# Layer-one halving width, per-block step order on the vector and tensor engines, and the tensor engine's prologue

A Trainium2 kernel in raw Bass, reviewed for correctness before it was run.

## The reference

~~~python
import numpy as np
import jax
import jax.numpy as jnp
def _softmax(x, axis=-1):
    return jax.nn.softmax(x, axis=axis)
def _gelu(x):
    return jax.nn.gelu(x, approximate=True)
def _silu(x):
    return jax.nn.silu(x)
def _sigmoid(x):
    return jax.nn.sigmoid(x)
def _layernorm(x, axis=-1, eps=1e-05):
    m = jnp.mean(x, axis=axis, keepdims=True)
    v = jnp.var(x, axis=axis, keepdims=True)
    return (x - m) / jnp.sqrt(v + eps)
def _scatter_add(tgt, idx, src, axis=0):
    return tgt.at[idx].add(src)
def _segment_sum(src, seg, n):
    return jax.ops.segment_sum(src, seg, n)
kernel_name = 'mk_gnn_resnorm_d1_gnn_r32_1c1727'
def setup_inputs(seed: int=0):
    np.random.seed(seed)
    _w = jnp.asarray
    def _rec_inputs():
        import jax
        import jax.numpy as jnp
        _gk = jax.random.key(seed)
        x = -0.001812 + 1 * jax.random.normal(jax.random.fold_in(_gk, 1), (3125, 32), jnp.float32)
        _s = jax.random.randint(jax.random.fold_in(_gk, 2), (25000,), 0, 3125, jnp.int32)
        _d = jax.random.randint(jax.random.fold_in(_gk, 3), (25000,), 0, 3125, jnp.int32)
        _loop = jnp.arange(3125, dtype=jnp.int32)
        src = jnp.concatenate([_s, _d, _loop])
        dst = jnp.concatenate([_d, _s, _loop])
        _o = jnp.argsort(dst, stable=True)
        src = src[_o]
        dst = dst[_o]
        edge_attr_10 = jax.random.uniform(jax.random.fold_in(_gk, 12), (53125, 10), jnp.float32, 0.0, 0.999998)
        edge_attr_3 = 0.00158508 + 0.999651 * jax.random.normal(jax.random.fold_in(_gk, 13), (53125, 3), jnp.float32)
        edge_weight = jax.random.uniform(jax.random.fold_in(_gk, 14), (53125,), jnp.float32, 0.0, 0.999997)
        return (x, src, dst, edge_attr_10, edge_attr_3, edge_weight)
    x, src, dst, edge_attr_10, edge_attr_3, edge_weight = _rec_inputs()
    def _L0_gnn_setup():
        import jax, jax.numpy as jnp
        import numpy as np
        SQRT3 = 3.0 ** 0.5
        def _mlp(emb, w1, w2):
            h = jax.nn.relu(emb @ w1 / jnp.sqrt(jnp.float32(w1.shape[0])))
            return h @ w2 / jnp.sqrt(jnp.float32(w2.shape[0]))
        key = jax.random.key(seed)
        ks = jax.random.split(key, 10)
        N, E = (10000, 5000)
        x = jax.random.normal(ks[0], (N, 32), jnp.float32)
        edge_src = jax.random.randint(ks[1], (E,), 0, N)
        edge_dst = jax.random.randint(ks[2], (E,), 0, N)
        edge_vec = jax.random.normal(ks[3], (E, 3), jnp.float32)
        emb = jax.random.uniform(ks[4], (E, 10), jnp.float32)
        norm = jax.random.uniform(ks[5], (E,), jnp.float32)
        fc1_w1 = jax.random.normal(ks[6], (10, 16), jnp.float32)
        fc1_w2 = jax.random.normal(ks[7], (16, 512), jnp.float32)
        fc2_w1 = jax.random.normal(ks[8], (10, 16), jnp.float32)
        fc2_w2 = jax.random.normal(ks[9], (16, 384), jnp.float32)
        return dict(x=x, edge_src=edge_src, edge_dst=edge_dst, edge_vec=edge_vec, emb=emb, norm=norm, num_nodes=N, fc1_w1=fc1_w1, fc1_w2=fc1_w2, fc2_w1=fc2_w1, fc2_w2=fc2_w2)
    _L0_gnn_all = _L0_gnn_setup()
    _L0_gnn_in = {k: v for k, v in _L0_gnn_all.items() if k in ('fc1_w1', 'fc1_w2', 'fc2_w1', 'fc2_w2')}
    del _L0_gnn_all
    return {'x': x, 'src': src, 'dst': dst, 'edge_attr_10': edge_attr_10, 'edge_attr_3': edge_attr_3, 'edge_weight': edge_weight, 'L0_gnn_fc1_w1': _L0_gnn_in['fc1_w1'], 'L0_gnn_fc1_w2': _L0_gnn_in['fc1_w2'], 'L0_gnn_fc2_w1': _L0_gnn_in['fc2_w1'], 'L0_gnn_fc2_w2': _L0_gnn_in['fc2_w2']}
def reference(x, src, dst, edge_attr_10, edge_attr_3, edge_weight, L0_gnn_fc1_w1, L0_gnn_fc1_w2, L0_gnn_fc2_w1, L0_gnn_fc2_w2):
    import jax
    import jax.numpy as jnp
    def _L0_gnn_ref(x, edge_src, edge_dst, edge_vec, emb, norm, num_nodes, fc1_w1, fc1_w2, fc2_w1, fc2_w2):
        import jax, jax.numpy as jnp
        import numpy as np
        SQRT3 = 3.0 ** 0.5
        def _mlp(emb, w1, w2):
            h = jax.nn.relu(emb @ w1 / jnp.sqrt(jnp.float32(w1.shape[0])))
            return h @ w2 / jnp.sqrt(jnp.float32(w2.shape[0]))
        E = edge_vec.shape[0]
        r = edge_vec / jnp.linalg.norm(edge_vec, axis=1, keepdims=True)
        sh1 = SQRT3 * r
        xs, xd = (x[edge_src], x[edge_dst])
        s1 = jnp.concatenate([xs[:, :8], xd[:, :8]], axis=1)
        v1 = jnp.concatenate([xs[:, 8:].reshape(E, 8, 3), xd[:, 8:].reshape(E, 8, 3)], axis=1)
        w = _mlp(emb, fc1_w1, fc1_w2)
        Wss = w[:, 0:128].reshape(E, 16, 8)
        Wvv = w[:, 128:256].reshape(E, 16, 8)
        Wsv = w[:, 256:384].reshape(E, 16, 8)
        Wvs = w[:, 384:512].reshape(E, 16, 8)
        a1 = 1.0 / jnp.sqrt(32.0)
        vdot1 = jnp.einsum('euk,ek->eu', v1, sh1) / SQRT3
        s_t = a1 * (jnp.einsum('eu,euw->ew', s1, Wss) + jnp.einsum('eu,euw->ew', vdot1, Wvv))
        v_t = a1 * (jnp.einsum('eu,euw->ew', s1, Wsv)[:, :, None] * sh1[:, None, :] + jnp.einsum('euk,euw->ewk', v1, Wvs))
        w2 = _mlp(emb, fc2_w1, fc2_w2)
        Ass = w2[:, 0:64].reshape(E, 8, 8)
        Avv = w2[:, 64:128].reshape(E, 8, 8)
        Bss = w2[:, 128:192].reshape(E, 8, 8)
        Bvv = w2[:, 192:256].reshape(E, 8, 8)
        Csv = w2[:, 256:320].reshape(E, 8, 8)
        Cvs = w2[:, 320:384].reshape(E, 8, 8)
        a2 = 1.0 / jnp.sqrt(16.0)
        vdot2 = jnp.einsum('euk,ek->eu', v_t, sh1) / SQRT3
        scal = a2 * (jnp.einsum('eu,euw->ew', s_t, Ass) + jnp.einsum('eu,euw->ew', vdot2, Avv))
        gates = a2 * (jnp.einsum('eu,euw->ew', s_t, Bss) + jnp.einsum('eu,euw->ew', vdot2, Bvv))
        vecs = a2 * (jnp.einsum('eu,euw->ew', s_t, Csv)[:, :, None] * sh1[:, None, :] + jnp.einsum('euk,euw->ewk', v_t, Cvs))
        edge_out = jnp.concatenate([jnp.tanh(scal), (vecs * jnp.tanh(gates)[:, :, None]).reshape(E, 24)], axis=1)
        edge_out = edge_out * norm[:, None]
        return jax.ops.segment_sum(edge_out, edge_dst, num_segments=num_nodes)
    x = _layernorm(x + _L0_gnn_ref(x, src, dst, edge_attr_3, edge_attr_10, edge_weight, 3125, L0_gnn_fc1_w1, L0_gnn_fc1_w2, L0_gnn_fc2_w1, L0_gnn_fc2_w2), axis=-1)
    return x
_drawn_inputs = setup_inputs
def setup_inputs(seed=0):
    import zlib
    import numpy as np
    out = dict(_drawn_inputs(seed))
    spreads = {}
    factors = {}
    for name, (base, spread) in spreads.items():
        noise = np.random.default_rng([zlib.crc32(name.encode()), seed]).standard_normal(out[name].shape)
        drawn = base * np.exp(spread * noise) if base else spread * noise
        out[name] = jnp.asarray(drawn.astype(out[name].dtype))
    for name, factor in factors.items():
        out[name] = (out[name] * factor).astype(out[name].dtype)
    return out
~~~

## The kernel before

This version passed the check below.

Parts that the change does not touch are left out, as marked.

~~~python
import math
from contextlib import ExitStack
import concourse.bass as bass
from concourse import mybir
F32 = mybir.dt.float32
BF16 = mybir.dt.bfloat16
I32 = mybir.dt.int32
ALU = mybir.AluOpType
ACT = mybir.ActivationFunctionType
AX = mybir.AxisListType
N = 3125
E = 53125
D = 32
P = 125
T = 5
BE = P * T
NB = E // BE
J = 16
W = 8
V1 = 16
V2 = 8
K1 = 6
K2 = 8
C1 = 4 * V1 * W
C2 = 6 * V2 * W
WIN = 64
HALF1 = 2
KS1 = K1 - 1
KS2 = K2 - 2
SLOTS = ((0, 0), (0, 1), (0, 2), (1, 0), (1, 1), (2, 0))
S = len(SLOTS)
NT = N // P
RING = 4
GROUPS = (((0, 2, 0), (2, 2, 2), (4, 1, 0)), ((0, 2, 2), (2, 2, 0), (4, 1, 2)))
NG = len(GROUPS[0])
SQRT3 = math.sqrt(3.0)
EPS = 1e-5
class Block:
    def __init__(self, turn, c):
        self.turn, self.c = turn, c
    def __add__(self, d):
        return Block(self.turn, self.c + d)
    def times(self, k, plus=0):
        if isinstance(self.turn, int):
            return k * (RING * self.turn + self.c) + plus
        return self.turn * (RING * k) + (k * self.c + plus)
    def turns(self, k, plus=0):
        return self.turn * k + (k * (self.c // RING) + plus)
    def pairs(self, k, plus=0):
        return self.turn * (RING // 2 * k) + (k * (self.c // 2) + plus)
    @property
    def known(self):
        return self.c if isinstance(self.turn, int) else min(max(self.c, RING), NB - RING)
    @property
    def real(self):
        return 0 <= self.c < NB or not isinstance(self.turn, int)
def program(nc, x, src, dst, emb, vec, weight, w11, w12, w21, w22, out):
    ctx = ExitStack()
    with ctx:
        def sb(name, shape, dt=F32):
            return ctx.enter_context(nc.sbuf_tensor(name, shape, dt))
        def sem(name):
            return ctx.enter_context(nc.semaphore(name))
        ident = sb("ident", [128, 128])
        iota_i = sb("iota_i", [P, P], I32)
        iota = sb("iota", [P, P])
        ones = sb("ones", [P, 1])
        slot_mask = sb("slot_mask", [S * J, 4])
        w2f = sb("w2f", [S * J, C1 + C2])
        w2part = [sb(f"w2part{n}", [S * J, C1 + C2], BF16) for n in range(3)]
        w2s = sb("w2s", [S * J, C1 + C2], BF16)
        w1bd = sb("w1bd", [T * 10, T, 2, J])
        ident_h = sb("ident_h", [P, P], BF16)
        rank_i = sb("rank_i", [WIN, 1], I32)
        rank = sb("rank", [WIN, 1])
        no_rows = sb("no_rows", [WIN, D])
        dst_b = sb("dst_b", [NB, BE], I32)
        dstf_b = sb("dstf_b", [NB, BE])
        wgt_b = sb("wgt_b", [NB, BE])
        n2_b = sb("n2_b", [NB, BE])
        nrm_b = sb("nrm_b", [NB, BE])
        inv_b = sb("inv_b", [NB, BE])
        place_b = sb("place_b", [NB, BE])
        ext = sb("ext", [NB, 4])
        misfits = sb("misfits", [1, 1], I32)
        bases = sb("bases", [1, NB], I32)
        geo_dram = nc.dram_tensor("geo_dram", (E, 5), F32, kind="Internal").ap()
        place_dram = nc.dram_tensor("place_dram", (E,), F32, kind="Internal").ap()
        x_dram = nc.dram_tensor("x_dram", (N + WIN, D), F32, kind="Internal").ap()
        src_r = [sb(f"src{n}", [P, T], I32) for n in range(RING)]
        dst_r = [sb(f"dst{n}", [P, T], I32) for n in range(RING)]
        emb_r = [sb(f"emb{n}", [P, T * 10]) for n in range(RING)]
        geo_r = [sb(f"geo{n}", [P, T, 5]) for n in range(RING)]
        x_r = [sb(f"x{n}", [P, T, 2, D]) for n in range(RING)]
        h_r = [sb(f"h{n}", [P, T, 2, J]) for n in range(2)]
        hp_r = [sb(f"hp{n}", [P, 2, T, S, J], BF16) for n in range(2)]
        ht_r = [[sb(f"ht{k}_{n}", [S * J, T * P], BF16) for n in range(2)] for k in range(2)]
        f1_r = [sb(f"f1_{n}", [P, T, K1, V1]) for n in range(2)]
        f2_r = [sb(f"f2_{n}", [P, T, K2, V2]) for n in range(2)]
        embt_r = [sb(f"embt{n}", [T * 10, P]) for n in range(2)]
        p1_r = [sb(f"p1_{n}", [P, T, K1, V1, W]) for n in range(2)]
        p2_r = [sb(f"p2_{n}", [P, T, K2, V2, W]) for n in range(2)]
        vec_b = p2_r[1][0:NB].rearrange("p t k u w -> p (t k u w)")[:, 0:3 * BE].rearrange("p (e k) -> p e k", k=3)
        geo_b = p1_r[1][0:NB].rearrange("p t k u w -> p (t k u w)")[:, 0:5 * BE].rearrange("p (e k) -> p e k", k=5)
        th_r = [sb(f"th{n}", [P, T, 2, W]) for n in range(2)]
        eo_r = [sb(f"eo{n}", [P, T, W + D]) for n in range(2)]
        oh_r = [sb(f"oh{n}", [P, T, WIN]) for n in range(2)]
        far = sb("far", [P, T, WIN])
        place_r = [sb(f"place{n}", [WIN, BE]) for n in range(2)]
        window_r = [sb(f"window{n}", [WIN, D]) for n in range(2)]
        far_t = sb("far_t", [WIN, T, P])
        oht_r = [sb(f"oht{n}", [WIN, T, P]) for n in range(2)]
        tmp1 = sb("tmp1", [P, T, 3, V1])
        tmp5 = sb("tmp5", [P, T, V1])
        tmp2 = sb("tmp2", [P, T, 3, W])
        tmp3 = sb("tmp3", [P, T, 3, W])
        tmp4 = sb("tmp4", [P, T, 3, W])
        acc = sb("acc", [D, N + WIN])
        eo_all = sb("eo_all", [P, NB, T * D])
        eo_s = sb("eo_s", [P, T, D])
        dst_all = sb("dst_all", [P, NB, T], I32)
        dst_w = sb("dst_w", [P, T])
# ... lines 123 to 126 left out
        ps = ctx.enter_context(nc.psum_tensor("ps", [128, 8, 512], F32))
        embt_ps = ps[0:T * 10, 6, 0:P]
        h_ps = ps[0:P, 6, 128:128 + T * 2 * J]
        rows_ps = ps[0:P, 6, 288:288 + T * D].rearrange("p (t d) -> p t d", t=T)
        ht_ps = ps[0:S * J, 7, :].bitcast(BF16)[:, 0:T * (P + 1)].rearrange("r (t e) -> r t e", t=T)[:, :, 0:P]
        node_ps = ps[0:D, 7, 384:384 + WIN]
        sum1 = ps[0:P, 4, 0:T * KS1 * W].rearrange("p (t g w) -> p t g w", t=T, g=KS1)
        sum2 = ps[0:P, 5, 0:T * KS2 * W].rearrange("p (t g w) -> p t g w", t=T, g=KS2)
        w1_loaded = sem("w1_loaded")
        w2_loaded = sem("w2_loaded")
# ... lines 137 to 153 left out
        geo_stored = sem("geo_stored")
        misfit_parts = sem("misfit_parts")
        misfit_sum = sem("misfit_sum")
        misfits_ready = sem("misfits_ready")
        idx_loaded = [sem(f"idx_loaded{n}") for n in range(RING)]
# ... lines 159 to 214 left out
        HEAD = 5
        TURNS = (NB - 2 - HEAD) // RING
# ... lines 217 to 227 left out
        def _(sp):
# ... lines 229 to 264 left out
            sp.dma_start(bases[:], dst.rearrange("(b e) -> e b", b=NB)[0:1, :],
                         allow_slow_non_contiguous=True).then_inc(bases_loaded, 16)
            sp.dma_start(wgt_b[:], weight.rearrange("(b e) -> b e", b=NB)).then_inc(weight_loaded, 16)
            for t in range(T):
# ... lines 269 to 318 left out
        def _(pool):
            nc.gpsimd.memset(w1bd[:].rearrange("r t n j -> r (t n j)"), 0.0).then_inc(zeroed, 1)
            nc.gpsimd.memset(no_rows[:], 0.0).then_inc(zeroed, 1)
            nc.gpsimd.memset(ones[:], 1.0).then_inc(pool_consts, 1)
            nc.gpsimd.iota(iota_i[:], pattern=[[1, P]], base=0, channel_multiplier=0).then_inc(pool_consts, 1)
            nc.gpsimd.iota(rank_i[:], pattern=[[0, 1]], base=0, channel_multiplier=1).then_inc(pool_consts, 1)
# ... lines 325 to 350 left out
            def f1_make(b):
# ... lines 352 to 358 left out
                nc.gpsimd.tensor_tensor(f1[:, :, 0, :], tmp5[:], tmp1[:, :, 2, :], ALU.add).then_inc(f1_made, 1)
            def h_rest(b, part):
                pool.wait_ge(part_ready[part], b.times(1, 1))
                slot = [n for n, (k, _) in enumerate(SLOTS) if k == part][0]
                h = h_r[b.c % 2][:]
                nc.gpsimd.tensor_tensor(h, h, hp_r[b.c % 2][:, :, :, slot, :].rearrange("p k t j -> p t k j"),
# ... lines 365 to 386 left out
            with pool.If(flag):
                run(True)
            with pool.Else():
                run(False)
        @block.scalar
        def _(act):
# ... lines 393 to 404 left out
            def f1_copies(b):
# ... lines 406 to 408 left out
                if b.known >= 2:
                    act.wait_ge(p1_done, b.times(2 * NG, -2 * NG))
                xs = x_r[n][:]
                for k, of in ((1, xs[:, :, :, 0:8]), (2, xs[:, :, :, 0:8])) + tuple(
                        (3 + k, xs[:, :, :, 8 + k:D:3]) for k in range(3)):
                    nc.scalar.copy(f1[:, :, k, :].rearrange("p t (h u) -> p t h u", h=2), of).then_inc(f1_copied, 1)
            def one_hot(b):
# ... lines 416 to 423 left out
                if b.known >= 2:
                    act.wait_ge(node_done, b.times(1, -1))
                nc.scalar.activation(oh_r[b.c % 2][:], far[:], ACT.Relu, scale=-1.0, bias=ones[:]).then_inc(oh_done, 1)
            def f2_copies(b):
                if b.known >= 2:
                    act.wait_ge(p2_done, b.times(2 * NG, -2 * NG))
                act.wait_ge(sum1_done, b.times(1, 1))
                nc.scalar.copy(f2_r[b.c % 2][:, :, 2:5, :],
# ... lines 432 to 437 left out
            def hidden(b):
# ... lines 439 to 441 left out
                nc.scalar.activation(h_r[b.c % 2][:].rearrange("p t n j -> p (t n j)"), h_ps, ACT.Relu,
                                     scale=1.0 / math.sqrt(10.0)).then_inc(h_ready, 1)
            def h_part(b, part):
                slots = [n for n, (k, _) in enumerate(SLOTS) if k == part]
                if part == 0:
                    act.wait_ge(h_ready, b.times(1, 1))
                    if b.known >= 2:
                        act.wait_ge(ht_done[1], b.times(1, -1))
                else:
                    act.wait_ge(rest_ready, b.times(2, part))
                hp, h = hp_r[b.c % 2], h_r[b.c % 2]
                for k in range(2):
                    last = nc.scalar.copy(hp[:, k, :, slots[0]:slots[-1] + 1, :],
                                          h[:, :, k, :].unsqueeze(2).to_broadcast([P, T, len(slots), J]))
                last.then_inc(part_ready[part], 1)
            def ht_copy(b, k):
                if b.known >= 2:
                    act.wait_ge((w1_done, w2_done)[k], b.times(NG, -NG))
                act.wait_ge(ht_done[k], b.times(1, 1))
                nc.scalar.copy(ht_r[k][b.c % 2][:].rearrange("r (t e) -> r t e", t=T), ht_ps).then_inc(ht_copied[k], 1)
# ... lines 462 to 466 left out
            def destination_hot(b):
# ... lines 468 to 474 left out
                if b.known >= 2:
                    act.wait_ge(rows_done, b.times(1, -1))
                nc.scalar.activation(oht_r[n][:], far_t[:], ACT.Relu, scale=-1.0, bias=ones[0:WIN, :]).then_inc(oht_done, 1)
            def rows_copy(b):
                act.wait_ge(rows_done, b.times(1, 1))
# ... lines 480 to 522 left out
        def _(dve):
# ... lines 524 to 542 left out
            dve.wait_ge(place_ready, 1)
            link(nc.vector.tensor_reduce(ext[:, 0:1], place_b[:], AX.X, ALU.max))
            link(nc.vector.tensor_reduce(ext[:, 1:2], place_b[:], AX.X, ALU.min))
            link(nc.vector.tensor_scalar(ext[:, 0:1], ext[:, 0:1], 0.0, None, ALU.is_gt))
            link(nc.vector.tensor_scalar(ext[:, 1:2], ext[:, 1:2], 1.0 - WIN, None, ALU.is_lt))
            nc.vector.tensor_tensor(ext[:, 2:3], ext[:, 0:1], ext[:, 1:2], ALU.add).then_inc(misfit_parts, 1)
            dve.wait_ge(misfit_sum, 1)
            nc.vector.tensor_copy(misfits[:], ps[0:1, 5, 0:1]).then_inc(misfits_ready, 1)
            dve.wait_ge(norm_ready, 1)
            link(nc.vector.reciprocal(inv_b[:], nrm_b[:]))
# ... lines 553 to 569 left out
            last.then_inc(w2_ready, 1)
            nc.vector.memset(acc[:], 0.0)
            def f2_make(b, part):
                f2, dirs = f2_r[b.c % 2], directions(b, W)
                if part == 0:
                    dve.wait_ge(f2_copied, b.times(1, 1))
                    nc.vector.tensor_tensor(tmp2[:], sum1[:, :, 1:2, :].to_broadcast([P, T, 3, W]), dirs,
                                            ALU.mult).then_inc(f2_step, 1)
                elif part == 1:
                    dve.wait_ge(f2_step, b.times(5, 1))
                    nc.vector.tensor_tensor(f2[:, :, 5:8, :], tmp2[:], sum1[:, :, 2:5, :], ALU.add).then_inc(f2_step, 1)
                elif part == 2:
                    dve.wait_ge(f2_step, b.times(5, 2))
                    nc.vector.tensor_tensor(tmp3[:], f2[:, :, 5:8, :], dirs, ALU.mult).then_inc(f2_step, 1)
                else:
                    dve.wait_ge(f2_step, b.times(5, 3))
                    for k in range(2):
                        nc.vector.tensor_reduce(f2[:, :, k, :], tmp3[:].rearrange("p t k u -> p t u k"), AX.X,
                                                ALU.add).then_inc(f2_step, 1)
            def times(wps, f, p):
                _, t, k, u, w = p.shape
                k_w = wps.shape[2]
                if k_w == k:
                    return nc.vector.tensor_tensor(p.rearrange("p t k u w -> p t (k u) w"),
                                                   wps.rearrange("p t k (u w) -> p t (k u) w", w=w),
                                                   f.rearrange("p t k u -> p t (k u)").unsqueeze(3).to_broadcast([P, t, k * u, w]),
                                                   ALU.mult)
                return nc.vector.tensor_tensor(p, wps.rearrange("p t k (u w) -> p t k u w", w=w).to_broadcast([P, t, k, u, w]),
                                               f.unsqueeze(4).to_broadcast([P, t, k, u, w]), ALU.mult)
            def products1(b, first, end):
                f1, p1 = f1_r[b.c % 2], p1_r[b.c % 2]
                dve.wait_ge(f1_made, b.times(1, 1))
                if b.known >= 2 and first == 0:
                    dve.wait_ge(sum1_done, b.times(1, -1))
                for n in range(first, end):
                    t, tiles, bank = GROUPS[0][n]
                    wps = ps[0:P, bank:bank + tiles, :].rearrange("p t (g v) -> p t g v", g=4)
                    dve.wait_ge(w1_done, b.times(NG, n + 1))
                    times(wps[:, :, 0:3], f1[:, t:t + tiles, 0:3], p1[:, t:t + tiles, 0:3]).then_inc(p1_done, 1)
                    times(wps[:, :, 3:4], f1[:, t:t + tiles, 3:6], p1[:, t:t + tiles, 3:6]).then_inc(p1_done, 1)
            def fold1(b):
                p1 = p1_r[b.c % 2]
                dve.wait_ge(p1_done, b.times(2 * NG, 2 * NG))
                vv, ss = (p1[:, :, k].rearrange("p t u w -> p t (u w)") for k in (0, 1))
                nc.vector.tensor_tensor(ss, ss, vv, ALU.add).then_inc(fold1_done, 1)
            def halve1(b):
                p1 = p1_r[b.c % 2]
                dve.wait_ge(fold1_done, b.times(1, 1))
                lo, hi = (p1[:, :, 1:K1, a:a + HALF1, :].rearrange("p t k u w -> p t k (u w)") for a in (0, V1 - HALF1))
                nc.vector.tensor_tensor(lo, lo, hi, ALU.add).then_inc(half1_done, 1)
            def products2(b, first, end):
                f2, p2 = f2_r[b.c % 2], p2_r[b.c % 2]
                if first == 0:
                    dve.wait_ge(f2_step, b.times(5, 5))
                    if b.known >= 2:
                        dve.wait_ge(sum2_done, b.times(1, -1))
                for n in range(first, end):
                    t, tiles, bank = GROUPS[1][n]
                    wps = ps[0:P, bank:bank + tiles, 0:C2].rearrange("p t (g v) -> p t g v", g=6)
                    dve.wait_ge(w2_done, b.times(NG, n + 1))
                    times(wps[:, :, 0:5], f2[:, t:t + tiles, 0:5], p2[:, t:t + tiles, 0:5]).then_inc(p2_done, 1)
                    times(wps[:, :, 5:6], f2[:, t:t + tiles, 5:8], p2[:, t:t + tiles, 5:8]).then_inc(p2_done, 1)
            def fold2(b):
                p2 = p2_r[b.c % 2]
                dve.wait_ge(p2_done, b.times(2 * NG, 2 * NG))
                vv, ss = (p2[:, :, k:k + 2].rearrange("p t k u w -> p t (k u w)") for k in (0, 2))
                nc.vector.tensor_tensor(ss, ss, vv, ALU.add).then_inc(fold2_done, 1)
            def output(b, part):
                eo, geo = eo_r[b.c % 2], geo_r[b.c % RING]
                if part == 0:
                    dve.wait_ge(tanh_done, b.times(1, 1))
                    nc.vector.tensor_tensor(tmp4[:], sum2[:, :, 2:3, :].to_broadcast([P, T, 3, W]), directions(b, W),
                                            ALU.mult).then_inc(out_step, 1)
                elif part == 1:
                    dve.wait_ge(out_step, b.times(3, 1))
                    nc.vector.tensor_tensor(tmp4[:], tmp4[:], sum2[:, :, 3:6, :], ALU.add).then_inc(out_step, 1)
                elif part == 2:
                    if b.known >= 2:
                        dve.wait_ge(node_done, b.times(1, -1))
                        dve.wait_ge(eo_kept[b.c % 2], b.pairs(16))
                    nc.vector.tensor_tensor(eo[:, :, 0:2 * W], th_r[b.c % 2][:].rearrange("p t k w -> p t (k w)"),
                                            geo[:, :, 4:5].to_broadcast([P, T, 2 * W]), ALU.mult).then_inc(out_step, 1)
                else:
                    dve.wait_ge(out_step, b.times(3, 3))
                    nc.vector.tensor_tensor(eo[:, :, 2 * W:].rearrange("p t (u k) -> p t k u", k=3), tmp4[:],
                                            eo[:, :, 0:W].unsqueeze(2).to_broadcast([P, T, 3, W]), ALU.mult).then_inc(eo_done, 1)
            def accumulate(b):
                base = dve.value_load(bases[0:1, bass.ds(b.times(1), 1)], min_val=0, max_val=N - 1)
                dve.wait_ge(node_done, b.times(1, 1))
                if b.known >= 1:
                    dve.wait_ge(acc_done, b.times(1))
                nodes = acc[:, bass.ds(base, WIN)]
                nc.vector.tensor_tensor(nodes, nodes, node_ps, ALU.add).then_inc(acc_done, 1)
            def step(b):
                if b.real:
                    products1(b, 0, 2)
                if (b + -3).real:
                    accumulate(b + -3)
                if b.real:
                    products1(b, 2, NG)
                if (b + -1).real:
                    f2_make(b + -1, 0)
                if b.real:
                    fold1(b)
                if (b + -1).real:
                    f2_make(b + -1, 1)
                if b.real:
                    halve1(b)
                if (b + -1).real:
                    f2_make(b + -1, 2)
                if (b + -1).real:
                    f2_make(b + -1, 3)
                if (b + -2).real:
                    output(b + -2, 0)
                if (b + -1).real:
                    products2(b + -1, 0, 1)
                if (b + -2).real:
                    output(b + -2, 1)
                if (b + -1).real:
                    products2(b + -1, 1, NG)
                if (b + -2).real:
                    output(b + -2, 2)
                if (b + -1).real:
                    fold2(b + -1)
                if (b + -2).real:
                    output(b + -2, 3)
            step(Block(0, -2))
            step(Block(0, -1))
            dve.wait_ge(bases_loaded, 16)
            steps(dve, step, 3)
            flag = dve.value_load(misfits[0:1, 0:1], min_val=0, max_val=2 * NB)
            with dve.If(flag):
                dve.wait_ge(fb_loaded, 16)
                dve.wait_ge(acc_done, NB)
                nc.vector.memset(acc[:], 0.0).then_inc(fb_step, 1)
                dve.wait_ge(fb_step, 1)
                with dve.Fori(0, NB) as i:
                    nc.vector.tensor_copy(dst_w[:], dst_all[:, bass.ds(i, 1), :].rearrange("p b t -> p (b t)")).then_inc(fb_step, 1)
                    nc.vector.tensor_copy(eo_s[:].rearrange("p t d -> p (t d)"),
                                          eo_all[:, bass.ds(i, 1), :].rearrange("p b n -> p (b n)")).then_inc(fb_step, 1)
                    dve.wait_ge(fb_step, i * (2 + 2 * NT) + 3)
                    dve.sem_inc(fb_turn, 1)
                    with dve.Fori(0, NT) as m:
                        nc.vector.tensor_tensor(oh_w[:], iota[:].unsqueeze(1).to_broadcast([P, T, P]),
                                                dst_w[:].unsqueeze(2).to_broadcast([P, T, P]), ALU.is_equal).then_inc(fb_oh, 1)
                        dve.wait_ge(fb_oh, i * NT + m + 1)
                        nc.vector.tensor_scalar(dst_w[:], dst_w[:], -float(P), None, ALU.add).then_inc(fb_step, 1)
                        dve.wait_ge(fb_mm, i * NT + m + 1)
                        nodes = acc[:, bass.ds(m * P, P)]
                        nc.vector.tensor_tensor(nodes, nodes, ps[0:D, 0, 0:P], ALU.add).then_inc(fb_step, 1)
                        dve.wait_ge(fb_step, i * (2 + 2 * NT) + m * 2 + 5)
                nc.vector.engine_nop().then_inc(sums_ready, 1)
            with dve.Else():
                dve.wait_ge(acc_done, NB)
                nc.vector.engine_nop().then_inc(sums_ready, 1)
            turned = [0]
            def chain(ins):
                turned[0] += 1
                ins.then_inc(ln_step, 1)
                dve.wait_ge(ln_step, turned[0])
            def wide(a):
                return a.unsqueeze(2).to_broadcast([P, NT, D])
            dve.wait_ge(nodes_loaded, 16)
            dve.wait_ge(nodes_turned, 1)
            chain(nc.vector.tensor_tensor(yn[:].rearrange("p m d -> p (m d)"), xn[:].rearrange("p m d -> p (m d)"),
                                          ps[0:P].rearrange("p b c -> p (b c)")[:, 0:NT * D], ALU.add))
            chain(nc.vector.tensor_reduce(st[:, 0, :], yn[:], AX.X, ALU.add))
            chain(nc.vector.tensor_scalar(st[:, 0, :], st[:, 0, :], 1.0 / D, None, ALU.mult))
            chain(nc.vector.tensor_tensor(yn[:], yn[:], wide(st[:, 0, :]), ALU.subtract))
            chain(nc.vector.tensor_tensor(xn[:], yn[:], yn[:], ALU.mult))
            chain(nc.vector.tensor_reduce(st[:, 5, :], xn[:], AX.X, ALU.add))
            nc.vector.tensor_scalar(st[:, 1, :], st[:, 5, :], 1.0 / D, EPS, ALU.mult, ALU.add).then_inc(var_ready, 1)
            dve.wait_ge(std_ready, 1)
            chain(nc.vector.reciprocal(st[:, 3, :], st[:, 2, :]))
            chain(nc.vector.tensor_tensor(st[:, 4, :], st[:, 3, :], st[:, 1, :], ALU.mult))
            chain(nc.vector.tensor_tensor(st[:, 4, :], st[:, 4, :], st[:, 3, :], ALU.mult))
            chain(nc.vector.tensor_scalar(st[:, 4, :], st[:, 4, :], -0.5, 1.5, ALU.mult, ALU.add))
            chain(nc.vector.tensor_tensor(st[:, 3, :], st[:, 3, :], st[:, 4, :], ALU.mult))
            nc.vector.tensor_tensor(yn[:], yn[:], wide(st[:, 3, :]), ALU.mult).then_inc(y_ready, 1)
        @block.tensor
        def _(pe):
            idn = ident[0:P, 0:P]
            pe.wait_ge(pool_consts, 5)
            def ht(b, k):
                pe.wait_ge(part_ready[2], b.times(1, 1))
                if k == 1:
                    pe.wait_ge(ht_copied[0], b.times(1, 1))
                elif b.known >= 1:
                    pe.wait_ge(ht_copied[1], b.times(1))
                if k == 0 and b.known >= 4:
                    pe.wait_ge(acc_done, b.times(1, -3))
                for t in range(T):
                    last = nc.tensor.transpose(ht_ps[:, t, :],
                                               hp_r[b.c % 2][:, k, t].rearrange("p s j -> p (s j)"), ident_h[:])
                last.then_inc(ht_done[k], 1)
            def w(b, k, n):
                if n == 0:
                    pe.wait_ge(ht_copied[k], b.times(1, 1))
                    if k == 0 and b.known == 0:
                        pe.wait_ge(w2_ready, 1)
                if k == 0 and n < 2 and b.known == 1:
                    pe.wait_ge(p1_done, 2 * NG)
                if n == 2:
                    pe.wait_ge((p1_done, p2_done)[k], b.times(2 * NG, 2))
                elif k == 0 and b.known >= 2:
                    pe.wait_ge(p2_done, b.times(2 * NG, 2 * (n + 2 - 2 * NG)))
                elif k == 1 and n == 0:
                    pe.wait_ge(p1_done, min_block(b + 1, 2 * NG, 4))
                elif k == 1:
                    pe.wait_ge(p1_done, min_block(b + 1, 2 * NG, 6))
                t, tiles, bank = GROUPS[k][n]
                cols = slice(0, C1) if k == 0 else slice(C1, C1 + C2)
                for i in range(tiles):
                    last = nc.tensor.matmul(ps[0:P, bank + i, 0:cols.stop - cols.start],
                                            ht_r[k][b.c % 2][:, P * (t + i):P * (t + i) + P], w2s[:, cols],
                                            start=True, stop=True)
                last.then_inc((w1_done, w2_done)[k], 1)
            def min_block(b, k, plus):
                return k * NB if isinstance(b.turn, int) and b.c >= NB else b.times(k, plus)
            def sums(u, left, p, dest):
                return nc.tensor.matmul(dest, idn, p[:, :, :, u, :], start=(u == 0), stop=(u == left - 1))
            def sum_1(b, u):
                left = V1 - HALF1
                if u == 0:
                    pe.wait_ge(half1_done, b.times(1, 1))
                    if b.known >= 1:
                        pe.wait_ge(f2_step, b.times(5, -3))
                last = sums(u, left, p1_r[b.c % 2][:, :, 1:K1], sum1)
                if u == left - 1:
                    last.then_inc(sum1_done, 1)
            def sum_2(b, u):
                if u == 0:
                    pe.wait_ge(fold2_done, b.times(1, 1))
                    if b.known == 0:
                        pe.wait_ge(misfits_ready, 1)
                    if b.known >= 1:
                        pe.wait_ge(out_step, b.times(3, -1))
                last = sums(u, V2, p2_r[b.c % 2][:, :, 2:K2], sum2)
                if u == V2 - 1:
                    last.then_inc(sum2_done, 1)
            def over_nodes(b):
                pe.wait_ge(oh_done, b.times(1, 1))
                pe.wait_ge(ht_copied[1], min_block(b + 3, 1, 1))
                pe.wait_ge(eo_done, b.times(1, 1))
                for t in range(T):
                    last = nc.tensor.matmul(node_ps, eo_r[b.c % 2][:, t, W:W + D], oh_r[b.c % 2][:, t, :],
                                            start=(t == 0), stop=(t == T - 1))
                last.then_inc(node_done, 1)
            def embt(b):
                n = b.c % RING
                pe.wait_ge(emb_loaded[n], b.turns(16, 16))
                if b.known >= 1:
                    pe.wait_ge(h_ready, b.times(1))
                nc.tensor.matmul(embt_ps, emb_r[n][:], idn, start=True, stop=True).then_inc(embt_done, 1)
            def rows(b):
                pe.wait_ge(window_loaded[b.c % 2], b.pairs(32, 32))
                pe.wait_ge(oht_done, b.times(1, 1))
                for t in range(T):
                    last = nc.tensor.matmul(rows_ps[:, t, :], oht_r[b.c % 2][:, t, :], window_r[b.c % 2][:],
                                            start=True, stop=True)
                last.then_inc(rows_done, 1)
            def first_layer(b):
                pe.wait_ge(embt_copied, b.times(1, 1))
                pe.wait_ge(rows_copied, b.times(1, 1))
                if b.known == 0:
                    pe.wait_ge(w1_loaded, 16 * 2 * T)
                nc.tensor.matmul(h_ps, embt_r[b.c % 2][:], w1bd[:].rearrange("r t n j -> r (t n j)"),
                                 start=True, stop=True).then_inc(h_done, 1)
            def step(b):
                def part(which, lo, hi):
                    if which == 1 and b.real:
                        for u in range(lo, hi):
                            sum_1(b, u)
                    if which == 2 and (b + -2).real:
                        for u in range(lo, hi):
                            sum_2(b + -2, u)
                if (b + 2).real:
                    embt(b + 2)
                    rows(b + 2)
                if (b + -3).real:
                    over_nodes(b + -3)
                part(2, 0, 2)
                if b.real:
                    w(b, 0, 2)
                part(2, 2, 4)
                if (b + 2).real:
                    first_layer(b + 2)
                if (b + -1).real:
                    w(b + -1, 1, 0)
                part(2, 4, 6)
                if (b + 1).real:
                    ht(b + 1, 0)
                part(2, 6, 8)
                if (b + -1).real:
                    w(b + -1, 1, 1)
                part(1, 0, 3)
                if (b + 1).real:
                    ht(b + 1, 1)
                part(1, 3, 6)
                if (b + -1).real:
                    w(b + -1, 1, 2)
                part(1, 6, 8)
                if (b + 1).real:
                    w(b + 1, 0, 0)
                part(1, 8, 11)
                if (b + 1).real:
                    w(b + 1, 0, 1)
                part(1, 11, V1 - HALF1)
            pe.wait_ge(misfit_parts, 1)
            nc.tensor.matmul(ps[0:1, 5, 0:1], ext[:, 2:3], ones[0:NB, :], start=True, stop=True).then_inc(misfit_sum, 1)
            step(Block(0, -2))
            pe.wait_ge(ident_ready, 1)
            step(Block(0, -1))
            steps(pe, step, 3)
            flag = pe.value_load(misfits[0:1, 0:1], min_val=0, max_val=2 * NB)
            with pe.If(flag):
                with pe.Fori(0, NB) as i:
                    with pe.Fori(0, NT) as m:
                        pe.wait_ge(fb_oh, i * NT + m + 1)
                        for t in range(T):
                            last = nc.tensor.matmul(ps[0:D, 0, 0:P], eo_s[:, t, :], oh_w[:, t, :],
                                                    start=(t == 0), stop=(t == T - 1))
                        last.then_inc(fb_mm, 1)
            with pe.Else():
                pe.nop()
            pe.wait_ge(sums_ready, 1)
            for m in range(NT):
                b, at = divmod(m * D, 512)
                last = nc.tensor.transpose(ps[0:P, b, at:at + D], acc[:, m:N:NT], ident[0:D, 0:D])
            last.then_inc(nodes_turned, 1)
def kernel(x, src, dst, edge_attr_10, edge_attr_3, edge_weight,
           L0_gnn_fc1_w1, L0_gnn_fc1_w2, L0_gnn_fc2_w1, L0_gnn_fc2_w2):
    import numpy as np
    import concourse.bacc as bacc
    from concourse.bass_utils import run_bass_kernel_spmd
    nc = bacc.Bacc("TRN2", target_bir_lowering=False, num_devices=1)
    given = {"x": x, "src": src, "dst": dst, "emb": edge_attr_10, "vec": edge_attr_3, "weight": edge_weight,
             "w11": L0_gnn_fc1_w1, "w12": L0_gnn_fc1_w2, "w21": L0_gnn_fc2_w1, "w22": L0_gnn_fc2_w2}
    arrays, args = {}, {}
    for name, a in given.items():
        a = np.ascontiguousarray(a)
        arrays[f"in_{name}"] = a
        args[name] = nc.dram_tensor(f"in_{name}", a.shape, mybir.dt.from_np(a.dtype), kind="ExternalInput").ap()
    args["out"] = nc.dram_tensor("out_y", (N, D), F32, kind="ExternalOutput").ap()
    program(nc, **args)
    r = run_bass_kernel_spmd(nc, [arrays], core_ids=[0])
    return r.results[0]["out_y"]
~~~

## The change

The change shifts layer-one reduction work from the tensor engine to the vector engine: `HALF1` goes from 2 to 4, so `halve1` folds four of the sixteen input channels and `sum_1` needs 12 accumulating matmuls instead of 14. It also reorders the block step so that all three layer-one product groups run back to back. The last layer-one weight matmul is issued ahead of `over_nodes`, and `accumulate` moves behind the first `f2_make`. The tensor engine's prologue becomes shorter, so it goes straight into the pipeline's first step.

~~~diff
--- before.py
+++ after.py
@@ -23,9 +23,9 @@
 K2 = 8
 C1 = 4 * V1 * W
 C2 = 6 * V2 * W
 WIN = 64
-HALF1 = 2
+HALF1 = 4
 KS1 = K1 - 1
 KS2 = K2 - 2
 SLOTS = ((0, 0), (0, 1), (0, 2), (1, 0), (1, 1), (2, 0))
 S = len(SLOTS)
@@ -661,15 +661,13 @@
                 nodes = acc[:, bass.ds(base, WIN)]
                 nc.vector.tensor_tensor(nodes, nodes, node_ps, ALU.add).then_inc(acc_done, 1)
             def step(b):
                 if b.real:
-                    products1(b, 0, 2)
+                    products1(b, 0, NG)
+                if (b + -1).real:
+                    f2_make(b + -1, 0)
                 if (b + -3).real:
                     accumulate(b + -3)
-                if b.real:
-                    products1(b, 2, NG)
-                if (b + -1).real:
-                    f2_make(b + -1, 0)
                 if b.real:
                     fold1(b)
                 if (b + -1).real:
                     f2_make(b + -1, 1)
@@ -845,14 +843,13 @@
                             sum_2(b + -2, u)
                 if (b + 2).real:
                     embt(b + 2)
                     rows(b + 2)
+                if b.real:
+                    w(b, 0, 2)
                 if (b + -3).real:
                     over_nodes(b + -3)
-                part(2, 0, 2)
-                if b.real:
-                    w(b, 0, 2)
-                part(2, 2, 4)
+                part(2, 0, 4)
                 if (b + 2).real:
                     first_layer(b + 2)
                 if (b + -1).real:
                     w(b + -1, 1, 0)
@@ -874,10 +871,8 @@
                 part(1, 8, 11)
                 if (b + 1).real:
                     w(b + 1, 0, 1)
                 part(1, 11, V1 - HALF1)
-            pe.wait_ge(misfit_parts, 1)
-            nc.tensor.matmul(ps[0:1, 5, 0:1], ext[:, 2:3], ones[0:NB, :], start=True, stop=True).then_inc(misfit_sum, 1)
             step(Block(0, -2))
             pe.wait_ge(ident_ready, 1)
             step(Block(0, -1))
             steps(pe, step, 3)
~~~

## The check

The check is the build for the chip, then a run in the instruction-level simulator with its race detector on. The run must end, and the outputs must be finite and agree with the reference within bounds. The ways it can end:

A. it passes
B. a data race: two accesses to the same memory (SBUF, PSUM or DRAM) that nothing orders, a PSUM bank conflict among them
C. a semaphore race: a wait that different increments can meet, or an increment or clear that is not ordered with a wait and can change what the wait sees
D. deadlock or hang: instructions wait on each other for ever, whether the build finds the cycle, the simulator stops, or the run times out
E. NaN or inf turns up in an output or on the way
F. wrong values: finite, but they differ from the reference by more than the check allows
G. a read of memory that was never written or still holds another tile's data, or an access out of bounds
H. the build refuses the kernel: no space, an operand or instruction that the hardware rules do not allow, or a check of the builder such as low-precision accumulation
I. the chip stops the program with an error

## The review, before the run

**Halving width.** With `HALF1 = 4`, `lo` covers u 0..3 and `hi` covers u 12..15, so the two ranges are disjoint. `sum_1` has `left = 12` and sums u 0..11. The parts (0,3), (3,6), (6,8), (8,11), (11,12) issue each u once. `start` falls on u = 0, and `stop` and the `sum1_done` increment on u = 11. `halve1` still waits `fold1_done`, and `sum_1` still waits `half1_done`. The arithmetic is right, with only a small change in rounding order.

**Vector order.** `products1(b, 0, NG)` now needs `w1_done` at 3b+3 before `accumulate(b-3)`. The tensor engine issues `w(b, 0, 2)` before `over_nodes(b-3)`, so there is no cycle. `w(b, 0, 2)` waits `p1_done` at 6b+2, which the first product group supplies. The weights for groups 0 and 1 were issued in the previous step.

`f2_make(b-1, 0)` needs `f2_copied`, which follows `sum1_done` of block b-1. That sum ended in the previous tensor step, so moving this call ahead of `accumulate` is safe.

**Node sums in bank 7.** `over_nodes(b-3)` still waits `oh_done`, `ht_copied[1]` and `eo_done`, all from earlier steps. `ht(b+1, 0)` waits `acc_done` at b-2, which is the `accumulate(b-3)` of the same vector step. Everything ahead of that call depends on tensor work already issued.

**Second-layer sums in bank 5.** `part(2, 0, 4)` issues the same four matmuls as the two former parts. `fold2_done` and `out_step` still guard them. The group remains one accumulation from u = 0 to u = 7.

**Product weights in banks 0 to 3.** The waits in `w` are unchanged. Only the position of `w(b, 0, 2)` moves, and its bank 0 is still guarded by `p1_done` at 6b+2.

**Tensor prologue.** This is the place that deserves the least trust. The change deletes `pe.wait_ge(misfit_parts, 1)` and the matmul `ps[0:1, 5, 0:1]` that carried `.then_inc(misfit_sum, 1)`. No added line puts either back. The tensor block is shown in full, and it holds no other increment of `misfit_sum`.

The consumer is unchanged. The vector prologue increments `misfit_parts`, then runs `dve.wait_ge(misfit_sum, 1)` and copies `ps[0:1, 5, 0:1]` into `misfits`. Increments available: 0. Value required: 1. The left-out lines hold declarations and shared helpers, or belong to other engines or to the vector prologue. An increment there would be odd, because the awaited value is a cross-partition sum in PSUM that this matmul produced.

The vector engine therefore stops before `misfits_ready`, before the reciprocal of `nrm_b`, and before `last.then_inc(w2_ready, 1)`. The tensor engine can run `step(Block(0, -2))` at most. In `step(Block(0, -1))`, `w` for block 0 with k = 0 and n = 0 holds at `pe.wait_ge(w2_ready, 1)`, if an earlier wait has not already stopped it. `sum_2` of block 0 would also need `misfits_ready`. No `p1_done`, `sum1_done` or `acc_done` ever arrives, so the other engines run dry and `sums_ready` is never given.

**Could something else come first?** If `misfit_sum` had another source, the copy would read a PSUM word that nothing had written, which would be an uninitialised read. A race would need conflicting accesses that nothing orders before the stall. The prologue before that wait is otherwise unchanged, and the reordered steady-state code is never reached. Shapes and operands of the changed instructions stay legal: `lo` and `hi` remain same-shape slices, and `sum1` keeps 200 columns.

Chances: A 2%, B 1%, C 1%, D 93%, E 0.5%, F 0.5%, G 1%, H 0.5%, I 0.5%.

Forecast: D

## The result

The version deadlocked.

~~~text
DeadlockException: Deadlock detected!
simulate(): machine quiescent with 23 timeline(s) still parked — deadlock:
  core 0 I-118: parked on SemWait { wait: SyncWait { sync_type: semaphore, id: 118, ant_name: Some("geo_ready"), wait_mode: sem_ge_imm, wait_value: Some(1), wait_reg: None }, receive_overhead_ns: 0 }
  core 0 I-1715: parked on SemWait { wait: SyncWait { sync_type: semaphore, id: 160, ant_name: Some("rest_ready"), wait_mode: sem_ge_imm, wait_value: Some(1), wait_reg: None }, receive_overhead_ns: 8 }
  core 0 I-1716: parked on DeviceAcquire { device: Engine { engine: Activation, component: WAIT_STAGE }, role: OTHER, parts: DeviceParts { mask: 65535, mode: 0 } }
  core 0 I-1718: parked on DeviceAcquire { device: Engine { engine: Activation, component: WAIT_STAGE }, role: OTHER, parts: DeviceParts { mask: 65535, mode: 0 } }
  core 0 I-1719: parked on DeviceAcquire { device: Engine { engine: Activation, component: WAIT_STAGE }, role: OTHER, parts: DeviceParts { mask: 65535, mode: 0 } }
  core 0 I-1720: parked on DeviceAcquire { device: Engine { engine: Activation, component: WAIT_STAGE }, role: OTHER, parts: DeviceParts { mask: 65535, mode: 0 } }
  core 0 I-1721: parked on DeviceAcquire { device: Engine { engine: Activation, component: WAIT_STAGE }, role: OTHER, parts: DeviceParts { mask: 65535, mode: 0 } }
  core 0 I-1722: parked on DeviceAcquire { device: Engine { engine: Activation, component: WAIT_STAGE }, role: OTHER, parts: DeviceParts { mask: 65535, mode: 0 } }
  core 0 I-1723: parked on DeviceAcquire { device: Engine { engine: Activation, component: WAIT_STAGE }, role: OTHER, parts: DeviceParts { mask: 65535, mode: 0 } }
  core 0 I-1725: parked on DeviceAcquire { device: Engine { engine: Activation, component: WAIT_STAGE }, role: OTHER, parts: DeviceParts { mask: 65535, mode: 0 } }
  core 0 I-1733: parked on DeviceAcquire { device: Engine { engine: Activation, component: ISSUE_QUEUE }, role: OTHER, parts: DeviceParts { mask: 65535, mode: 0 } }
  core 0 I-2518: parked on SemWait { wait: SyncWait { sync_type: semaphore, id: 121, ant_name: Some("misfit_sum"), wait_mode: sem_ge_imm, wait_value: Some(1), wait_reg: None }, receive_overhead_ns: 7 }
  core 0 I-2520: parked on DeviceAcquire { device: Engine { engine: DVE, component: WAIT_STAGE }, role: OTHER, parts: DeviceParts { mask: 65535, mode: 0 } }
  core 0 I-2522: parked on DeviceAcquire { device: Engine { engine: DVE, component: WAIT_STAGE }, role: OTHER, parts: DeviceParts { mask: 65535, mode: 0 } }
~~~

## The repair

A later version passed the same check. Against the failing version:

~~~diff
--- before.py
+++ after.py
@@ -18,19 +18,19 @@
 J = 16
 W = 8
 V1 = 16
 V2 = 8
 K1 = 6
 K2 = 8
 C1 = 4 * V1 * W
 C2 = 6 * V2 * W
 WIN = 64
-HALF1 = 4
+HALF1 = 3
 KS1 = K1 - 1
 KS2 = K2 - 2
 SLOTS = ((0, 0), (0, 1), (0, 2), (1, 0), (1, 1), (2, 0))
 S = len(SLOTS)
 NT = N // P
 RING = 4
 GROUPS = (((0, 2, 0), (2, 2, 2), (4, 1, 0)), ((0, 2, 2), (2, 2, 0), (4, 1, 2)))
 NG = len(GROUPS[0])
 SQRT3 = math.sqrt(3.0)
@@ -866,18 +866,20 @@
                 if (b + -1).real:
                     w(b + -1, 1, 2)
                 part(1, 6, 8)
                 if (b + 1).real:
                     w(b + 1, 0, 0)
                 part(1, 8, 11)
                 if (b + 1).real:
                     w(b + 1, 0, 1)
                 part(1, 11, V1 - HALF1)
+            pe.wait_ge(misfit_parts, 1)
+            nc.tensor.matmul(ps[0:1, 5, 0:1], ext[:, 2:3], ones[0:NB, :], start=True, stop=True).then_inc(misfit_sum, 1)
             step(Block(0, -2))
             pe.wait_ge(ident_ready, 1)
             step(Block(0, -1))
             steps(pe, step, 3)
             flag = pe.value_load(misfits[0:1, 0:1], min_val=0, max_val=2 * NB)
             with pe.If(flag):
                 with pe.Fori(0, NB) as i:
                     with pe.Fori(0, NT) as m:
                         pe.wait_ge(fb_oh, i * NT + m + 1)
~~~

## Which parts matter

Each of these was run through the same check:

- only the part of the repair at lines 27 to 27 (from `HALF1 = 4`) of the failing version: deadlocked, as before
- only the part of the repair at lines 875 to 875 (from `step(Block(0, -2))`) of the failing version: passed the check

## Why

**The waiter.** In its prologue the vector engine computes two flags per block in `ext`. It adds them with `.then_inc(misfit_parts, 1)`, runs `dve.wait_ge(misfit_sum, 1)`, and only then copies `ps[0:1, 5, 0:1]` into `misfits`. All of this comes before its first `step(Block(0, -2))`.

**The missing producer.** In the version before, the tensor engine ran `pe.wait_ge(misfit_parts, 1)` ahead of its own `step(Block(0, -2))`. It then issued the matmul that sums `ext[:, 2:3]` over the 85 blocks (`NB` = 53125 / 625), carrying `.then_inc(misfit_sum, 1)`. The change deletes both statements and puts neither back. The handshake was vector, tensor, vector, and its middle leg is gone. The semaphore stays at 0 against a required 1. This is not a cycle of waits: one wait has no increment anywhere in the code shown.

**How the message follows.** I-2518 is parked on `misfit_sum` with `wait_value: Some(1)`. I-2520 and I-2522 are held behind it in the `DVE` wait stage. Behind that wait in code order stand `misfits_ready`, the reciprocal of `nrm_b`, `w2_ready`, the clearing of `acc` and every block step.

The scalar engine's I-1715 waits for `rest_ready` to reach 1. In `h_part` that is `b.times(2, part)` for block 0, part 1. Part 2 would need `rest_ready` at 2, and only part 2 raises `part_ready[2]`. The tensor engine's `ht(b + 1, 0)` in `step(Block(0, -1))` needs `part_ready[2]` at 1. So the tensor engine stops there at the latest, before `w(b + 1, 0, 0)` and its wait on `w2_ready`.

I-118 waits on `geo_ready`, whose producer is in lines left out. The reciprocal stuck behind the vector wait makes it a plausible dependant, and the pool's missing `rest_ready` may follow from it. The text shown does not prove either link. The message also prints 14 of the 23 parked timelines, and none of those can be tied to the tensor engine or the pool.

**The repair.** Restoring `pe.wait_ge(misfit_parts, 1)` and the matmul ahead of `step(Block(0, -2))` passed on its own. It is a cure: the producer is back, and the value copied into `misfits` is again the sum that the later `If(flag)` tests.

Setting `HALF1` to 3 on its own deadlocked as before, so it has nothing to do with the fault. The run that passed kept `HALF1 = 4`, the merged `products1(b, 0, NG)`, the moved `accumulate`, and `w(b, 0, 2)` ahead of `over_nodes`. Those parts of the change therefore pass the check once the prologue is whole. Why the later version chose 3 is not settled by anything shown.

## On a chip

Yes: the vector engine would wait on a semaphore that nothing raises, and the execute would end in a timeout instead of a result (not run on a chip). This rests on the code and on the Trainium skill's "Debugging Trainium Hangs", which names unsatisfiable semaphore waits as a cause of kernel hangs.

## The review in hindsight

The review was right. The deciding step was to treat the deleted prologue lines as the producer half of a handshake and count: "Increments available: 0. Value required: 1." It also closed the halving width and the reordered waits as safe, and the run with only the prologue restored bears that out.

One detail is loose. The review says the tensor engine can run `step(Block(0, -2))` "at most", then places its stop at `pe.wait_ge(w2_ready, 1)` in the next step, hedged with "if an earlier wait has not already stopped it". In that step `ht(b + 1, 0)` stands ahead of `w(b + 1, 0, 0)` and waits for `part_ready[2]`. The scalar engine, parked at `rest_ready` 1, could never raise it, so the tensor engine stops there or earlier and does not reach the `w2_ready` wait. This does not affect the forecast.

## What to carry to other kernels

When a change deletes an instruction, list every semaphore it incremented and search the other engines for waits on each one. A wait that is reached, asks for a positive value and has no increment left stops its engine for good, and everything behind it in that engine's program order stops too. Check one-off prologue handshakes as carefully as the loop: here the reordered steady-state code passed once the prologue was restored, so the two deleted lines were what stopped the kernel.
